# A change to a kernel

A Trainium2 kernel in Tile. Each change is traced through the code before it is run; then its result is given, and at the end why.

## The inputs

From the reference program:

~~~python
kernel_name = 'mk_adj_preln_d4_adj_128_3893f7'
~~~

The reference program's inputs, by name, type and shape:

~~~text
x: float32 [2708, 128]
adj: float32 [2708, 2708]
L1_gnn_msg_w: float32 [128, 256]
L1_gnn_msg_b: float32 [128]
L1_gnn_upd_w: float32 [128, 256]
L1_gnn_upd_b: float32 [128]
L1_gnn_ln_w: float32 [128]
L1_gnn_ln_b: float32 [128]
L2_gnn_W_msg: float32 [128, 128]
L2_gnn_b_msg: float32 [128]
L2_gnn_W_ih: float32 [384, 128]
L2_gnn_W_hh: float32 [384, 128]
L2_gnn_b_ih: float32 [384]
L2_gnn_b_hh: float32 [384]
L3_gnn_ff0_w: float32 [2, 128, 128]
L3_gnn_ff1_w: float32 [2, 128, 128]
L3_gnn_attn_w: float32 [2, 256]
L3_gnn_g1: float32 [128]
L3_gnn_b1: float32 [128]
L3_gnn_g2: float32 [128]
L3_gnn_b2: float32 [128]
~~~

## The kernel

This version passes the check below. Parts that the changes do not touch are left out, as marked.

~~~python
from contextlib import ExitStack
import concourse.bass as bass
import concourse.tile as tile
from concourse import mybir
from concourse._compat import with_exitstack
from concourse.masks import make_identity
F32 = mybir.dt.float32
BF16 = mybir.dt.bfloat16
AF = mybir.ActivationFunctionType
ALU = mybir.AluOpType
AX = mybir.AxisListType
U16 = mybir.dt.uint16
I32 = mybir.dt.int32
U8 = mybir.dt.uint8
PSUM = bass.MemoryType.PSUM
P = 128
N = 2708
D = 128
NT = (N + P - 1) // P
FULL = N // P
TAIL = N - FULL * P
CH = 512
CHUNKS = [(c, min(CH, N - c)) for c in range(0, N, CH)]
# ... lines 24 to 28 left out
NB = (N + JB - 1) // JB
S = 8
E = P
GROUPS = [(t, min(4, NT - t)) for t in range(0, NT, 4)]
# ... lines 33 to 38 left out
def listed_layers(ctx: ExitStack, tc: tile.TileContext, x, adj, w, out, flag):
    nc = tc.nc
    const = ctx.enter_context(tc.tile_pool(name="const", bufs=1))
    small = ctx.enter_context(tc.tile_pool(name="small", bufs=3))
    dram = ctx.enter_context(tc.tile_pool(name="dram", bufs=1, space=bass.MemoryType.DRAM))
    wdram = ctx.enter_context(tc.tile_pool(name="wdram", bufs=2, space=bass.MemoryType.DRAM))
    ps = ctx.enter_context(tc.tile_pool(name="ps", bufs=2, space=PSUM))
    def bank(name):
        return ps.tile([P, CH], F32, tag="ps", name=name)
    xs = const.tile([P, NT, D], F32, name="xs")
    h = const.tile([P, NT, D], F32, name="hs")
    adjT = dram.tile([P, NT, N], F32, name="adjT")
# ... lines 51 to 59 stand in the diff
    def load(pool, name, shape=None):
        t = pool.tile(list(shape or w[name].shape), F32, name=name)
        nc.sync.dma_start(t, w[name])
        return t
    def load_columns(pool, name):
        k = w[name].shape[0] // P
        t = pool.tile([P, k], F32, name=name)
        nc.sync.dma_start(t, w[name].rearrange("(k p) -> p k", p=P), allow_slow_non_contiguous=True)
        return t
    def load_rows(pool, name):
# ... lines 70 to 100 left out
    def turn(dst, p, rows, k, first=0, copy=None):
        for q in range(k):
            m = size(first + q)
            nc.tensor.transpose(p[:, q * P : q * P + m], rows(q)[0:m, :], ident[0:m, 0:m])
        n = span(first, k)[1]
        (copy or nc.vector.tensor_copy)(dst, p[:, 0:n])
    late = ctx.enter_context(tc.tile_pool(name="late", bufs=1))
    lists = ExitStack()
    keep = lists.enter_context(tc.tile_pool(name="keep", bufs=1))
    val = keep.tile([P, NT, NB, S], F32, name="val")
    col = keep.tile([P, NT, NB, S], U16, name="col")
    own = keep.tile([P, NT], F32, name="own")
    total = keep.tile([P, len(GROUPS) + 1, len(GROUPS)], F32, name="total")
    nc.gpsimd.memset(total, 0.0)
    nc.gpsimd.memset(own, 0.0)
    inv = keep.tile([P, NT], F32, name="inv_deg")
# ... lines 117 to 119 left out
    C = 4 * S + R + 1
    count = keep.tile([P, P], F32, name="count")
    nc.gpsimd.iota(count, [[1, P]], base=0, channel_multiplier=0, allow_small_or_imprecise_dtypes=True)
    count_h = keep.tile([P, P], BF16, name="count_h")
    nc.gpsimd.tensor_copy(count_h, count)
    ident_h = keep.tile([P, P], BF16, name="ident_h")
    nc.gpsimd.tensor_copy(ident_h, ident)
    part = keep.tile([P, 1], F32, name="part")
    nc.gpsimd.iota(part, [[0, 1]], base=0, channel_multiplier=1, allow_small_or_imprecise_dtypes=True)
    before = keep.tile([P, P], BF16, name="before")
    nc.gpsimd.tensor_scalar(before, count, part, None, ALU.is_gt)
# ... lines 131 to 137 stand in the diff
    for q in range(2):
        nc.gpsimd.tensor_copy(xb[q][:, :, 4 * S : 4 * S + R], part.unsqueeze(1).to_broadcast([P, NB, R]))
    LATER = NT - 3
    AT_ONCE = 3
    WIDE = 4
    def near_blocks(n):
        return range(n * P // JB, (n * P + size(n) - 1) // JB + 1)
    late_blocks = [(n, b) for n in range(LATER, NT - 1) for b in range(NB) if b not in near_blocks(n)]
    nc.gpsimd.memset(val[:, NT - 1, :, :], 0.0)
    nc.gpsimd.memset(col[:, NT - 1, :, :], 0.0)
    hT = keep.tile([D, N], F32, name="hT1")
    fix = lists.enter_context(tc.tile_pool(name="l1c", bufs=1))
# ... lines 150 to 158 left out
    def turn_rows(g):
        t, k = GROUPS[g]
        c, n = span(t, k)
        turn(hT[:, c : c + n], bank("p_h1"), lambda q: h[:, t + q, :], k, t, nc.scalar.copy)
    def blocks_of(g):
        return 4 * g, min(4, NB - 4 * g)
    def destinations(g):
        b0, bn = blocks_of(g)
        p = bank("p_d")
        pv = p.rearrange("p (b d) -> p b d", b=4)
        for b in range(b0, b0 + bn):
            k = width(b)
            nc.tensor.matmul(pv[0:k, b - b0, :], hT[:, b * JB : b * JB + k], msg_wT[:, 1, :], start=True, stop=True)
        whole = bn if width(b0 + bn - 1) == JB else bn - 1
        state["d", g] = [
            (pv[0:k, q0:q1, :], [d3[0:k, b0 + q0 : b0 + q1, q, :] for q in range(3)], q0, q1, k)
            for q0, q1, k in ((0, whole, JB), (whole, bn, width(NB - 1)))
            if q1 > q0
        ]
        for src, dst, q0, q1, k in state["d", g]:
            nc.scalar.copy(dst[0], src)
    def split_destinations(g):
        rest = d_rest
        for src, dst, q0, q1, k in state.pop(("d", g)):
            r = rest[0:k, q0:q1, :]
            nc.vector.tensor_tensor(r, src, dst[0], ALU.subtract)
            nc.scalar.copy(dst[1], r)
            nc.gpsimd.tensor_tensor(dst[2], r, dst[1], ALU.subtract)
    def sum_rows(t, k):
        for q in range(t, t + k):
            junk = pool.tile([P, D], F32, name="junk")
            nc.scalar.activation(junk, xs[:, q, :], AF.Copy, accum_out=flat[:, 0, q : q + 1])
        v = flat[:, 0, t : t + k]
        nc.gpsimd.tensor_scalar(v, v, -1.0 / D, None, ALU.mult)
    def sum_squares(t, k):
        for q in range(t, t + k):
            junk = pool.tile([P, D], F32, name="junk")
            nc.scalar.activation(
                junk, xs[:, q, :], AF.Square, bias=flat[:, 0, q : q + 1], accum_out=flat[:, 1, q : q + 1]
            )
        shift, ve, rstd, tmp = (flat[:, q, t : t + k] for q in range(4))
        nc.gpsimd.tensor_scalar(ve, ve, 1.0 / D, EPS, ALU.mult, ALU.add)
        nc.gpsimd.tensor_tensor(rstd, ve, minus_half[:, 0:k], ALU.pow)
        nc.gpsimd.tensor_tensor(tmp, rstd, rstd, ALU.mult)
        nc.gpsimd.tensor_tensor(tmp, tmp, ve, ALU.mult)
        nc.gpsimd.tensor_scalar(tmp, tmp, -0.5, 1.5, ALU.mult, ALU.add)
        nc.gpsimd.tensor_tensor(rstd, rstd, tmp, ALU.mult)
        nc.gpsimd.tensor_tensor(shift, shift, rstd, ALU.mult)
    def normal_rows(dst, t, k):
        scale_rows(
            [dst[:, q, 0:D] for q in range(t, t + k)], tiles_of(xs, t, k),
            flat[:, 2, t : t + k], flat[:, 0, t : t + k], AF.Relu,
        )
    RING = 4
    WINDOW = CH + 16 * (len(GROUPS) - 2)
    l0, ending = ExitStack(), ExitStack()
    ordered = ExitStack()
    lastp = ending.enter_context(tc.tile_pool(name="l0z", bufs=1, side="right"))
# ... lines 217 to 225 stand in the diff
    LAST = len(GROUPS) - 1
    last_sums = lastp.tile([P, 2, D + 1], F32, name="sums5")
    cuts, accs, nears = {}, {}, {}
    def window(c):
        return 4 * JB * c, min(CH * (c + 1), N)
    def load_cut(c, s):
        g0, gk = GROUPS[s]
        lo, hi = window(c)
        if c < LAST:
            a = rows_a.tile([P, 4, WINDOW], F32, name="a")
        else:
            a = lastp.tile([P, gk, hi - lo], F32, name=f"z{s}")
        cuts[c, s] = a
        if gk == 4 and (c, s) != (0, 0):
            nc.sync.dma_start(
                a[:, :, 0 : hi - lo], adj[g0 * P : (g0 + 4) * P, lo:hi].rearrange("(t p) e -> p t e", p=P)
            )
            return
        for n in range(g0, g0 + gk):
            m = size(n)
            nc.sync.dma_start(a[0:m, n - g0, 0 : hi - lo], adj[n * P : n * P + m, lo:hi])
    def mask_near(c, s):
        g0, gk = GROUPS[s]
        lo = window(c)[0]
        a = cuts[c, s]
        for n in range(g0, g0 + gk):
            m = size(n)
            for b in near_blocks(n):
                if b // 4 != c:
                    continue
                e, k = b * JB, width(b)
                e0, e1 = max(n * P, e), min(n * P + m, e + k)
                p = lastp if c == LAST else marked
                v = nears[n, b] = p.tile([P, JB], F32, name=f"near{n}_{b}" if c == LAST else "near")
                nc.gpsimd.tensor_copy(v[0:m, 0:k], a[0:m, n - g0, e - lo : e - lo + k])
                nc.gpsimd.tensor_tensor(
                    v[0:m, e0 - e : e1 - e], a[0:m, n - g0, e0 - lo : e1 - lo],
                    offdiag[0:m, e0 - n * P : e1 - n * P], ALU.mult,
                )
    def list_cut(c, s, n):
        m = size(n)
        lo = window(c)[0]
        units = []
        for b in range(4 * c, min(4 * c + 4, NB)):
            if b in near_blocks(n):
                units.append((b, nears.pop((n, b))[0:m, 0 : width(b)]))
            elif n < LATER:
                units.insert(0, (b, cuts[c, s][0:m, n - GROUPS[s][0], b * JB - lo : b * JB - lo + width(b)]))
        for k in range(0, len(units), 2):
            for b, v in units[k : k + 2]:
                nc.vector.max(val[0:m, n, b, :], v)
            for b, v in units[k : k + 2]:
                nc.vector.max_index(col[0:m, n, b, :], val[0:m, n, b, :], v)
    def work_cut(c, s):
        g0, gk = GROUPS[s]
        t0, tk = GROUPS[c]
        i0, iw = span(g0, gk)
# ... lines 283 to 296 stand in the diff
        js = list(range(t0, t0 + tk))
        turns = [js[q : q + 2] for q in range(0, tk, 2)] if gk < 4 == tk else [[j] for j in js]
        for js in turns:
            p = turnp.tile([P, CH], F32, name="p_T")
            k, n = size(js[0]), len(js)
            for i, j in enumerate(js):
                for q in range(gk):
                    m, e = size(g0 + q), j * P - lo
                    nc.tensor.transpose(
                        p[0:k, i * iw + q * P : i * iw + q * P + m], a[0:m, q, e : e + k], ident[0:m, 0:m]
                    )
            aT = turned.tile([P, CH], F32, name="aT")
            nc.scalar.copy(aT[0:k, 0 : n * iw], p[0:k, 0 : n * iw])
# ... lines 310 to 312 left out
            if c > 0 and todo and gk == 4:
# ... lines 314 to 316 left out
        e0, e1 = t0 * P - lo, t0 * P - lo + span(t0, tk)[1]
        whole = gk if gk == 4 else gk - 1
        sign = pool.tile([P, 4, CH], BF16, name="sign")
        nc.scalar.activation(
            sign[:, 0:whole, 0 : e1 - e0], a[:, 0:whole, e0:e1], AF.Sign, accum_out=total[:, s, c : c + 1]
        )
        if whole < gk:
            nc.scalar.activation(
                sign[0:TAIL, whole, 0 : e1 - e0], a[0:TAIL, whole, e0:e1], AF.Sign,
                accum_out=total[0:TAIL, s + 1, c : c + 1],
            )
        if c == s:
# ... lines 329 to 335 stand in the diff
                )
# ... lines 337 to 354 stand in the diff
        for q in range(k):
            nc.scalar.activation(part_x[:, q, :], sums_of(g, q), AF.Identity, scale=inv[:, t + q : t + q + 1])
        nc.gpsimd.tensor_tensor(xs[:, t : t + k, :], xs[:, t : t + k, :], part_x[:, 0:k, :], ALU.add)
    def enter(g):
        t, k = GROUPS[g]
        invert(g)
        for q in range(k):
            m = size(t + q)
            nc.vector.scalar_tensor_tensor(
                xs[0:m, t + q, :], sums_of(g, q)[0:m, :], inv[0:m, t + q : t + q + 1], xs[0:m, t + q, :],
                op0=ALU.mult, op1=ALU.add,
            )
        state["m", g] = moments(tiles_of(xs, t, k), "n1")
    def rows(g):
# ... lines 369 to 376 stand in the diff
        load_cut(0, s)
    nc.vector.tensor_scalar(offdiag, ident, -1.0, 1.0, ALU.mult, ALU.add)
    nc.gpsimd.memset(last_sums, 1.0)
    nc.gpsimd.memset(h0[:, :, D], 1.0)
    state["m", -1] = moments(tiles_of(xs, 0, 4), "n0")
# ... lines 382 to 390 stand in the diff
                [h0[:, q, 0:D] for q in range(4)], tiles_of(xs, 0, 4), *factors(*state.pop(("m", -1))), AF.Relu
# ... lines 392 to 405 stand in the diff
                ((normal_rows, 5),),
# ... lines 407 to 428 stand in the diff
            for v, name in ((upd_b, "upd_b"), (ln_w, "ln_w"), (ln_b, "ln_b"), (msg_b, "msg_b")):
                nc.sync.dma_start(v, w[name].partition_broadcast(P))
        if (c, s) == (2, 3):
            W_msgT, W_ihT, W_hhT = load(late, "W_msgT"), load(late, "W_ihT"), load(late, "W_hhT")
            b_msg, b_ih, b_hh = load_columns(late, "b_msg"), load_columns(late, "b_ih"), load_columns(late, "b_hh")
            ff0T, ff0, ff1T = load(late, "ff0T"), load(late, "ff0"), load(late, "ff1T")
            attn = load_columns(late, "attn")
            gain1, shift1, gain2, shift2 = (load_columns(late, v) for v in ("g1", "b1", "g2", "b2"))
# ... lines 437 to 450 stand in the diff
    gate_b = late.tile([P, 2], F32, name="gate_b")
    half_b = late.tile([P, 1], F32, name="half_b")
    NX = 2 * D + 4
    w_x = late.tile([P, NX], F32, name="w_x")
    def late_weights():
        nc.vector.tensor_tensor(gate_b, b_ih[:, 0:2], b_hh[:, 0:2], ALU.add)
        nc.vector.tensor_scalar(gate_b, gate_b, 0.5, None, ALU.mult)
        nc.vector.tensor_scalar(half_b, b_hh[:, 2:3], 0.5, None, ALU.mult)
        nc.vector.tensor_copy(w_x[:, 0 : 2 * D], ff0T)
# ... lines 460 to 464 left out
    with (
        tc.tile_pool(name="l1i", bufs=2, reuse_waits="tile") as work,
        tc.tile_pool(name="l1w", bufs=1, reuse_waits="tile") as once,
        tc.tile_pool(name="l1s", bufs=4, reuse_waits="tile") as selpool,
        tc.tile_pool(name="l1b", bufs=3, reuse_waits="tile") as three,
        tc.tile_pool(name="l1y", bufs=2, space=PSUM, reuse_waits="tile") as ypool,
        tc.tile_pool(name="l1m", bufs=2, space=PSUM, reuse_waits="tile") as mpool,
        tc.tile_pool(name="l1p", bufs=1, space=PSUM, reuse_waits="tile") as acc,
        tc.tile_pool(name="l1r", bufs=1, space=PSUM, reuse_waits="tile") as rpool,
    ):
        def split(dst, src, rest):
            nc.scalar.copy(dst[0], src)
            nc.vector.tensor_tensor(rest, src, dst[0], ALU.subtract)
            nc.scalar.copy(dst[1], rest)
            nc.gpsimd.tensor_tensor(dst[2], rest, dst[1], ALU.subtract)
        def count_rows(t):
            some = work.tile([P, NB, S], BF16, name="some")
            nc.vector.tensor_scalar(some, val[:, t, :, :], 0.0, None, ALU.is_gt)
            with nc.allow_low_precision("counts up to 8"):
                nc.vector.reduce_sum(rows_n[:, t, :], some, AX.X)
# ... lines 485 to 502 left out
        def list_late(t):
            units = state.pop(("late", t), [])
            for n, b, a in units:
                nc.vector.max(val[0 : size(n), n, b, :], a)
            for n, b, a in units:
                nc.vector.max_index(col[0 : size(n), n, b, :], val[0 : size(n), n, b, :], a)
        WIDE_AT = (len(late_blocks) + AT_ONCE - 1) // AT_ONCE + 1
        pieces = [(b, min(WIDE, NB - 1 - b)) for b in range(0, NB - 1, WIDE)]
        def load_wide():
            cols = state["wide"] = work.tile([P, WIDE, JB], F32, name="cols_a")
            for i, (b, k) in enumerate(pieces):
                nc.sync.dma_start(
                    cols[i * TAIL : (i + 1) * TAIL, 0:k, :],
                    adj[FULL * P : N, b * JB : (b + k) * JB].rearrange("r (b e) -> r b e", e=JB),
                )
        def list_wide():
            cols = state.pop("wide")
            tops = once.tile([P, WIDE, S], F32, name="tops")
            tops_at = once.tile([P, WIDE, S], U16, name="tops_at")
# ... lines 522 to 526 left out
            for i, (b, k) in enumerate(pieces):
                for dst, src in ((val, tops), (col, tops_at)):
# ... lines 529 to 531 left out
        def rank(t):
            p = rpool.tile([P, CH], F32, tag="r", name="p_r")
            nc.tensor.matmul(p[:, 0:NB], before, rows_n[:, t, :], start=True, stop=True)
            nc.vector.tensor_copy(ends[:, t, :], p[:, 0:NB])
            nc.vector.tensor_copy(ends4, p[:, 0:NB].unsqueeze(2).to_broadcast([P, NB, R]))
        def describe(t):
            x = xb[t % 2]
            rest = once.tile([P, NB, S], F32, name="v_r")
            split([x[:, :, q * S : (q + 1) * S] for q in range(3)], val[:, t, :, :], rest)
            nc.gpsimd.tensor_copy(x[:, :, 3 * S : 4 * S], col[:, t, :, :])
            nc.gpsimd.tensor_copy(x[:, :, C - 1], ends[:, t, :])
        def select_rows(t):
# ... lines 544 to 548 left out
        def finish_rows(t):
            sel = state[t]["sel"]
            nc.vector.tensor_tensor(sel, sel, later, ALU.subtract)
        def fetch(t, half):
# ... lines 553 to 560 left out
            nc.scalar.copy(
                st["lead"][:, half * HB : (half + 1) * HB, 0 : R + 1], y[:, :, 4 * S : C]
            )
            if half == 0:
                nc.scalar.copy(st["line"], y[:, 0:HP, 4 * S])
            st["ys"].append(y)
        def place(t):
# ... lines 568 to 571 left out
            hot = once.tile([P, NB, S], F32, name="hot")
            nc.vector.tensor_tensor(
                hot,
                count[:, 0:S].unsqueeze(1).to_broadcast([P, NB, S]),
                slot.unsqueeze(2).to_broadcast([P, NB, S]),
                ALU.is_equal,
            )
            picked = once.tile([P, NB, 4, S], F32, name="picked")
            for half, y in enumerate(st.pop("ys")):
                bs = slice(half * HB, (half + 1) * HB)
                nc.vector.tensor_tensor(
                    picked[:, bs, :, :],
                    y[:, :, 0 : 4 * S].rearrange("p b (q s) -> p b q s", s=S),
                    hot[:, bs, :].unsqueeze(2).to_broadcast([P, HB, 4, S]),
# ... lines 586 to 589 left out
            with nc.allow_low_precision("column numbers"):
                nc.vector.tensor_reduce(where[:, 0:NB], picked[:, :, 3, :], AX.X, ALU.max)
            nc.vector.reduce_sum(value, picked[:, :, 0:3, :], AX.XY)
# ... lines 593 to 610 left out
        def pass_on(t):
            st = state[t]
            p = rpool.tile([P, 2 * CH], BF16, tag="r", name="p_w")
            nc.tensor.transpose(p[:, 0:E], st.pop("where"), ident_h)
            turned = work.tile([NB, E], BF16, name="where_T")
            nc.scalar.copy(turned, p[0:NB, 0:E])
            passed = wdram.tile([NB, E], BF16, name="passed")
            nc.sync.dma_start(passed, turned)
            st["spread"] = once.tile([P, NB, E], BF16, name="spread")
            nc.sync.dma_start(
                st["spread"].rearrange("p b e -> p (b e)"), passed.rearrange("b e -> (b e)").partition_broadcast(P)
            )
        def columns(t):
            st = state[t]
            st["cols"] = work.tile([P, NB, E], BF16, name="cols")
            nc.vector.tensor_scalar(st["cols"], st.pop("spread"), part, None, ALU.is_equal)
# ... lines 627 to 635 left out
        def sources(k):
            if k not in projected:
                project(k)
            pv = projected.pop(k).rearrange("p (t c d) -> p t c d", t=2, c=2)
# ... lines 640 to 644 left out
            if m == P:
                bv = msg_b.unsqueeze(1).unsqueeze(1).to_broadcast([P, 2, 2, D])
                nc.vector.tensor_tensor(sb, pv, bv, ALU.add)
            else:
                for q in range(2):
                    mq = size(2 * k + q)
                    nc.vector.tensor_tensor(sb[0:mq, q, :, :], pv[0:mq, q, :, :], bv[0:mq, :, :], ALU.add)
# ... lines 652 to 692 left out
        def close_tile(t):
# ... lines 694 to 698 left out
            first, k = GROUPS[g]
            if t == first + k - 1:
                p = aggs[g]
                aggs[g] = once.tile([D, 4, P], F32, name="aggT")
                if m < P:
                    nc.scalar.copy(aggs[g][:, 0 : k - 1, :], p[:, 0 : k - 1, :])
                    nc.scalar.copy(aggs[g][:, k - 1, 0:m], p[:, k - 1, 0:m])
                else:
                    nc.scalar.copy(aggs[g][:, 0:k, :], p[:, 0:k, :])
        STEPS = 8
        ups, mixed = {}, {}
        def mix(g):
            t, k = GROUPS[g]
# ... lines 712 to 718 left out
        def update(g, step):
            t, k = GROUPS[g]
            if step == 0:
# ... lines 722 to 726 left out
                pv = mixed.pop(g).rearrange("p (t d) -> p t d", t=4)
                bv = upd_b.unsqueeze(1).to_broadcast([P, 4, D])
                whole = k if size(t + k - 1) == P else k - 1
                nc.vector.tensor_tensor(u[:, 0:whole, :], pv[:, 0:whole, :], bv[:, 0:whole, :], ALU.add)
                if whole < k:
                    nc.vector.tensor_tensor(u[0:TAIL, whole, :], pv[0:TAIL, whole, :], upd_b[0:TAIL, :], ALU.add)
                ups[g] = [u]
            u = ups[g][0]
            rows = tiles_of(u, 0, k)
            if step == 1:
                nc.scalar.activation(u[:, 0:k, :], u[:, 0:k, :], AF.Gelu)
            if step == 2:
                nc.vector.tensor_tensor(u[:, 0:k, :], u[:, 0:k, :], h[:, t : t + k, :], ALU.add)
                ups[g].append(moments(rows, "n1u"))
            if step in (3, 6):
                ups[g].append(factors(*ups[g].pop()))
            if step == 4:
                scale_rows(rows, rows, *ups[g].pop(), AF.Identity)
                for v, op in ((ln_w, ALU.mult), (ln_b, ALU.add)):
                    nc.gpsimd.tensor_tensor(u[:, 0:k, :], u[:, 0:k, :], v.unsqueeze(1).to_broadcast([P, k, D]), op)
            if step == 5:
                nc.vector.tensor_tensor(xs[:, t : t + k, :], xs[:, t : t + k, :], u[:, 0:k, :], ALU.add)
                ups[g].append(moments(tiles_of(xs, t, k), "n2"))
            if step == 7:
                scale_rows(tiles_of(h, t, k), tiles_of(xs, t, k), *ups[g].pop(), AF.Relu)
                ups.pop(g)
        def updates(t):
            for g, (first, k) in enumerate(GROUPS):
# ... lines 755 to 758 left out
        def period(t, between=()):
# ... lines 760 to 763 left out
            for k in range(GB):
# ... lines 765 to 768 left out
                if k == 0 and c:
                    pass_on(t + 1)
                if k == 1 and a:
                    rank(t + 3)
                if k == 1 and last:
                    gather(t - 1, GB - 2)
                elif k in (3, 5) and now:
# ... lines 776 to 781 left out
                elif k in (3, 5) and now:
                    gather(t, k - 2)
                if k == 1:
                    if now and t % 2 == 0 and t + 2 < NT:
                        project(t // 2 + 1)
                    for g, (first, n) in enumerate(GROUPS):
# ... lines 788 to 791 left out
                if k == 1 and a:
                    describe(t + 3)
                if k == 2:
                    if now and t % 2 == 0 and t + 2 < NT:
                        sources(t // 2 + 1)
                    if a:
                        select_rows(t + 3)
                    if now and t + 4 < NT:
                        count_rows(t + 4)
# ... lines 801 to 803 left out
                if k == 3 and c:
                    columns(t + 1)
                if k == 3 and b:
                    place(t + 2)
                if k == 4 and a:
                    finish_rows(t + 3)
                if k == 4:
                    load_late(t + 1)
                    if t + 1 == WIDE_AT:
                        load_wide()
                if k == GB - 1:
                    list_late(t)
                    if t == WIDE_AT:
                        list_wide()
        def fetch_both(t):
            for half in range(2):
                fetch(t, half)
# ... lines 821 to 844 stand in the diff
        for step, n in ((put_values, 0), (put_rest, 0), (finish_rows, 2)):
            step(n)
        if True:
            period(0)
            for t in range(1, NT + 1):
                period(t)
            for t in range(NT + 1, NT + 1 + STEPS):
                updates(t)
        ordered.close()
        puts.close()
        SETS = len(GROUPS) + 1
        lost = fix.tile([P, 4, NT], F32, name="lost1")
        nc.vector.reduce_sum(lost[:, 0, :], rows_n, AX.X)
        nc.vector.tensor_scalar(lost[:, 1, :], own, 0.0, None, ALU.is_gt)
# ... lines 859 to 862 left out
        nc.vector.reduce_sum(
            found[:, 0 : SETS - 2], lost[:, 0, 0 : NT - 2].rearrange("p (s t) -> p s t", t=4), AX.X
        )
        nc.vector.tensor_copy(found[:, SETS - 2 : SETS], lost[:, 0, NT - 2 : NT])
        nc.vector.reduce_sum(there, total, AX.X)
        nc.vector.tensor_tensor(there, there, found, ALU.not_equal)
        nc.vector.reduce_sum(flag, there, AX.X)
        over = fix.tile([P, 2], F32, name="over1")
        many = once.tile([P, NT, NB], BF16, tag="picked", name="many")
        nc.vector.tensor_tensor(many, ends, rows_n, ALU.add)
        nc.vector.tensor_scalar(many, many, float(E), None, ALU.is_gt)
        nc.vector.reduce_sum(over[:, 0:1], many, AX.XY)
        nc.vector.tensor_scalar(many, val[:, :, :, S - 1], 0.0, None, ALU.is_gt)
        nc.vector.reduce_sum(over[:, 1:2], many, AX.XY)
# ... lines 877 to 879 left out
    l3 = ctx.enter_context(tc.tile_pool(name="l3", bufs=1))
# ... lines 881 to 895 left out
    accs = ctx.enter_context(tc.tile_pool(name="l23p", bufs=1, space=PSUM))
# ... lines 897 to 921 left out
    def products(run, numbers, pool, ahead, before=None):
# ... lines 923 to 952 left out
    def banks_of(run, numbers):
        return [
            accs.tile([P, CH], F32, tag=f"acc{b}", name="att")[:, 0 : 3 * (D + 1)].rearrange("p (s d) -> p s d", s=3)
            for b in numbers[0 : (2 * run[1] + 2) // 3]
        ]
    def in_place(run, banks):
        r0, rn = run
        sums = [banks[s // 3][:, s % 3, :] for s in range(2 * rn)]
        inv3 = out_pool.tile([P, 2 * MOST], F32, name="inv3")
        for k in range(2):
            for q0, q1 in ((0, rn - 1), (rn - 1, rn)):
                m, s = size(r0 + q1 - 1), k * rn
                if q1 > q0:
                    nc.vector.reciprocal(
                        inv3[0:m, s + q0 : s + q1], banks[s // 3][0:m, (s + q0) % 3 : (s + q1 - 1) % 3 + 1, D]
                    )
        return sums, inv3, False
    def evacuate(run, banks):
# ... lines 971 to 977 left out
        while s < 2 * rn:
# ... lines 979 to 982 left out
            elif s + k - 1 in tails:
                k -= 1
            copy = nc.vector.tensor_copy if s // 3 % 3 == 2 else nc.scalar.copy
            copy(res[0:m, s : s + k, :], banks[s // 3][0:m, s % 3 : s % 3 + k, :])
            s += k
        nc.vector.reciprocal(inv3[:, 0 : 2 * rn], res[:, 0 : 2 * rn, D])
        return [res[:, s, :] for s in range(2 * rn)], inv3, True
    def close(run, sums, first):
        res, inv3, whole = sums
# ... lines 992 to 1004 left out
        rows = tiles_of(att, 0, n)
        mv = moments(rows, "n4")
        yield 4.5
        scale_rows(rows, rows, *factors(*mv), AF.Identity)
# ... lines 1009 to 1031 left out
        nc.gpsimd.tensor_scalar(less[:, 0:k0, :], xs[:, t0 : t0 + k0, :], -1.0, None, ALU.add)
# ... lines 1033 to 1043 left out
    def close_run(run, sums, apart=9):
        for first in range(0, run[1], 2):
            follow(close(run, sums, first))
            yield apart
    with (
        tc.tile_pool(name="l2a", bufs=3) as apool,
        tc.tile_pool(name="l2g", bufs=1) as pool,
        tc.tile_pool(name="l2z", bufs=2) as zpool,
        tc.tile_pool(name="l3v", bufs=4) as vpool,
        tc.manual_schedule(),
    ):
        def aggregate(t0, k0, pa, j0):
            c, n = span(t0, k0)
            jn = min(PIECE, NT - j0)
            a = apool.tile([P, PIECE, CH], F32, name="a2")
# ... lines 1059 to 1063 left out
            nc.vector.tensor_scalar(mask[:, j0 : j0 + most, c : c + n], a[:, 0:most, 0:n], 0.0, None, ALU.is_gt)
            if most < jn:
                m = size(j0 + most)
                nc.gpsimd.tensor_scalar(
                    mask[0:m, j0 + most, c : c + n], a[0:m, most, 0:n], 0.0, None, ALU.is_gt
                )
            for j in range(j0, j0 + jn):
# ... lines 1071 to 1074 left out
                spend(n / CH)
                advance()
        def finish_chunk(t0, k0, pa):
            c, n = span(t0, k0)
            u = n / CH
            aggc = pool.tile([D, CH], F32, tag="t2", name="aggc")
            nc.scalar.copy(aggc[:, 0:n], pa[:, 0:n])
            hc = zpool.tile([D, CH], F32, name="hc")
            turn(hc[:, 0:n], bank("p_h2"), lambda q: h[:, t0 + q, :], k0, t0, nc.scalar.copy)
# ... lines 1084 to 1091 left out
            msg = pool.tile([D, CH], F32, name="msg")
            nc.scalar.activation(msg[:, 0:n], p[:, 0:n], AF.Relu, bias=b_msg[:, 0:1])
            prz = [accs.tile([P, CH], F32, tag=f"acc{2 + k}", name="p_rz") for k in range(2)]
            ph = accs.tile([P, CH], F32, tag="acc4", name="p_hn")
            pi = accs.tile([P, CH], F32, tag="acc5", name="p_in")
            nc.tensor.matmul(ph[:, 0:n], W_hhT[:, 2 * D : 3 * D], hc[:, 0:n], start=True, stop=True)
            half_n = pool.tile([D, CH], F32, tag="t1", name="half_n")
# ... lines 1099 to 1101 left out
            gate = pool.tile([D, 2, CH], F32, name="gate")
# ... lines 1103 to 1107 left out
            nn = pool.tile([D, CH], F32, tag="t2", name="nn")
# ... lines 1109 to 1114 left out
            y = pool.tile([D, CH], F32, tag="t1", name="y2")
# ... lines 1116 to 1125 left out
            for q0, q1, m in ((0, whole, P), (whole, k0, TAIL)):
                if q1 > q0:
                    xv = xs[0:m, t0 + q0 : t0 + q1, :]
                    pv = p[0:m, q0 * D : q1 * D].rearrange("p (q d) -> p q d", d=D)
                    nc.vector.tensor_tensor(xv, xv, pv, ALU.add)
            x_rows, h_rows = tiles_of(xs, t0, k0), tiles_of(h3, t0, k0)
# ... lines 1132 to 1140 left out
            zT = zpool.tile([D, CH], F32, name="z3T")
# ... lines 1142 to 1147 left out
            for q in range(k0):
# ... lines 1149 to 1155 left out
                nc.scalar.copy(score[0:m, t, :], p[0:m, 2 * D : NX])
# ... lines 1157 to 1171 left out
            nc.scalar.copy(turned[0 : 2 * k0, :], p[0 : 2 * k0, 0:P])
# ... lines 1173 to 1180 left out
        for g, (t0, k0) in enumerate(GROUPS):
            pa = accs.tile([P, CH], F32, tag=f"acc{g % 2}", name="p_agg")
# ... lines 1183 to 1190 left out
    out_pool = ctx.enter_context(tc.tile_pool(name="l3o", bufs=2))
    wide = out_pool.tile([P, 2, NT * 4], F32, name="wide")
    sv = score.rearrange("p t c -> p (t c)")
    nc.vector.tensor_scalar(wide[:, 0, :], sv, LIMIT, None, ALU.is_gt)
    nc.vector.tensor_scalar(wide[:, 1, :], sv, -LIMIT, None, ALU.is_lt)
    over = out_pool.tile([P, 1], F32, name="over3")
    nc.vector.reduce_sum(over, wide, AX.XY)
# ... lines 1198 to 1201 left out
    with tc.tile_pool(name="l3w", bufs=5) as wpool, tc.manual_schedule():
# ... lines 1203 to 1212 left out
def dense_layers(ctx: ExitStack, tc: tile.TileContext, x, adj, w, out):
    nc = tc.nc
    const = ctx.enter_context(tc.tile_pool(name="const", bufs=1))
    small = ctx.enter_context(tc.tile_pool(name="small", bufs=4))
    ps = ctx.enter_context(tc.tile_pool(name="ps", bufs=2, space=PSUM))
    def bank(name):
        return ps.tile([P, CH], F32, tag="ps", name=name)
    xs = const.tile([P, NT, D], F32, name="xs")
    hs = const.tile([P, NT, D + 1], F32, name="hs")
    h = hs[:, :, 0:D]
    nc.vector.memset(xs[:, NT - 1, :], 0.0)
    nc.vector.memset(hs[:, :, D : D + 1], 1.0)
    nc.sync.dma_start(xs[:, 0:FULL, :], x[0 : FULL * P, :].rearrange("(t p) d -> p t d", p=P))
    nc.sync.dma_start(xs[0:TAIL, FULL, :], x[FULL * P : N, :])
# ... lines 1227 to 1255 left out
    def layer_norm(dst, src, groups, relu=False, gain=None, shift=None):
        with tc.tile_pool(name="ln", bufs=1) as pool:
# ... lines 1258 to 1261 left out
            nc.vector.reduce_sum(mean, src, AX.X)
# ... lines 1263 to 1265 left out
            nc.vector.reduce_sum(var, sq, AX.X)
            nc.vector.tensor_scalar(var, var, 1.0 / D, EPS, ALU.mult, ALU.add)
            nc.scalar.activation(tmp, var, AF.Sqrt)
            nc.vector.reciprocal(rstd, tmp)
# ... lines 1270 to 1276 left out
            elif gain is None:
# ... lines 1278 to 1282 left out
    def rows_to_T(dst, rows):
        for t0 in range(0, NT, 4):
            p = bank("p_rT")
            ts_ = range(t0, min(t0 + 4, NT))
            for k, t in enumerate(ts_):
                nc.tensor.transpose(p[:, k * P : k * P + size(t)], rows[0 : size(t), t, :], ident[0 : size(t), 0 : size(t)])
            c = min(4 * P, N - t0 * P)
            nc.vector.tensor_copy(dst[:, t0 * P : t0 * P + c], p[:, 0:c])
    def block_T(dst, src, n, evacuate):
        for t0 in range(0, NT, 4):
# ... lines 1293 to 1296 left out
            pv = p.rearrange("p (k n) -> p k n", n=P)
            whole = sum(size(t) == P for t in ts_)
            evacuate(dst[:, t0 : t0 + whole, 0:n], pv[:, 0:whole, 0:n])
            if whole < len(ts_):
                evacuate(dst[0:TAIL, FULL, 0:n], pv[0:TAIL, whole, 0:n])
    layer_norm(h, xs, NT, relu=True)
    with tc.tile_pool(name="l0", bufs=3) as pool, tc.tile_pool(name="l0p", bufs=6, space=PSUM) as acc:
        G = 3
        for e0 in range(0, NT, G):
# ... lines 1306 to 1308 left out
            for n0 in range(0, FULL, 7):
# ... lines 1310 to 1313 left out
            nc.sync.dma_start(a[0:TAIL, FULL, 0:cw], adj[FULL * P : N, c0 : c0 + cw])
            accs = [acc.tile([P, D + 1], F32, tag="acc", name="acc0") for _ in es]
            for n in range(NT):
                for k, e in enumerate(es):
                    nc.tensor.matmul(
                        accs[k][0 : size(e), :],
# ... lines 1320 to 1324 left out
            for k, e in enumerate(es):
# ... lines 1326 to 1328 left out
                nc.vector.reciprocal(inv, accs[k][0:m, D : D + 1])
# ... lines 1330 to 1332 left out
                nc.vector.scalar_tensor_tensor(
                    xs[0:m, e, :], accs[k][0:m, 0:D], inv, xs[0:m, e, :], op0=ALU.mult, op1=ALU.add
                )
    layer_norm(h, xs, NT, relu=True)
    with tc.tile_pool(name="l1", bufs=1) as keep:
        hT = keep.tile([D, N], F32, name="hT1")
        sT = keep.tile([D, N], F32, name="sT")
        dT = keep.tile([D, N], F32, name="dT")
        agg = keep.tile([D, 2, N], F32, name="agg1")
# ... lines 1342 to 1349 left out
        with (
            tc.tile_pool(name="l1a", bufs=1) as apool,
            tc.tile_pool(name="l1s", bufs=2) as spool,
            tc.tile_pool(name="l1r", bufs=3) as rpool,
            tc.tile_pool(name="l1g", bufs=3) as gpool,
            tc.tile_pool(name="l1p", bufs=2, space=PSUM) as bpool,
        ):
            for t in range(NT):
# ... lines 1358 to 1365 left out
                for r0 in range(0, m, 4):
                    rows = rpool.tile([P, N], BF16, name="rows")
                    for q in range(4):
                        nc.sync.dma_start(rows[32 * q : 32 * q + 3, :], parts[r0 + q : r0 + q + 1, :, :])
                    for q in range(4):
# ... lines 1371 to 1373 left out
                        for s in range(2):
                            b = bpool.tile([P, 3 * CH], F32, name="b")
                            for c in range(0, HALF, CH):
                                n = min(CH, HALF - c)
                                nc.tensor.matmul(
                                    b[:, c : c + n],
                                    ones[32 * q : 32 * q + 3, :],
                                    rows[32 * q : 32 * q + 3, s * HALF + c : s * HALF + c + n],
# ... lines 1382 to 1390 left out
        u = keep.tile([P, NT, D], F32, name="u1")
# ... lines 1392 to 1400 left out
        layer_norm(u, u, NT, gain=ln_w, shift=ln_b)
        nc.vector.tensor_tensor(xs, xs, u, ALU.add)
    layer_norm(h, xs, NT, relu=True)
    with tc.tile_pool(name="l2", bufs=1) as keep:
        hT = keep.tile([D, N], F32, name="hT2")
        aggT = keep.tile([D, N], F32, name="agg2")
        rows_to_T(hT, h)
        bias = keep.tile([P, 2], F32, name="bias2")
        nc.vector.tensor_tensor(bias, b_ih[:, 0:2], b_hh[:, 0:2], ALU.add)
        with (
            tc.tile_pool(name="l2a", bufs=3) as apool,
            tc.tile_pool(name="l2t", bufs=2) as tpool,
            tc.tile_pool(name="l2p", bufs=2, space=PSUM) as acc,
        ):
            for t in range(NT):
# ... lines 1416 to 1419 left out
                block_T(aT, a, m, nc.vector.tensor_copy if t % 2 else nc.scalar.copy)
# ... lines 1421 to 1425 left out
        with tc.tile_pool(name="l2g", bufs=2) as pool, tc.tile_pool(name="l2q", bufs=1, space=PSUM) as gates:
            for c, n in CHUNKS:
# ... lines 1428 to 1430 left out
                msg = pool.tile([P, CH], F32, name="msg")
                nc.scalar.activation(msg[:, 0:n], p[:, 0:n], AF.Relu, bias=b_msg[:, 0:1])
                rz = []
                for k in range(2):
                    p = gates.tile([P, CH], F32, name=f"p_rz{k}")
                    nc.tensor.matmul(p[:, 0:n], W_ihT[:, k * D : (k + 1) * D], msg[:, 0:n], start=True, stop=False)
                    nc.tensor.matmul(p[:, 0:n], W_hhT[:, k * D : (k + 1) * D], hc, start=False, stop=True)
                    gate = pool.tile([P, CH], F32, name=f"gate{k}")
# ... lines 1439 to 1441 left out
                pi = gates.tile([P, CH], F32, name="p_in")
                nc.tensor.matmul(pi[:, 0:n], W_ihT[:, 2 * D : 3 * D], msg[:, 0:n], start=True, stop=True)
                ph = gates.tile([P, CH], F32, name="p_hn")
                nc.tensor.matmul(ph[:, 0:n], W_hhT[:, 2 * D : 3 * D], hc, start=True, stop=True)
                nn = pool.tile([P, CH], F32, name="nn")
# ... lines 1447 to 1451 left out
                y = pool.tile([P, CH], F32, name="y2")
# ... lines 1453 to 1455 left out
                for k in range((n + P - 1) // P):
# ... lines 1457 to 1460 left out
                    nc.vector.tensor_tensor(xs[0:m, t, :], xs[0:m, t, :], p[0:m, 0:D], ALU.add)
    layer_norm(h, xs, NT, relu=True)
    with tc.tile_pool(name="l3", bufs=1) as keep:
        hh = keep.tile([P, NT, 2, D], F32, name="hh")
        dst = keep.tile([P, 2, N], F32, name="dst")
        src = keep.tile([P, 2, NT], F32, name="src")
        att = keep.tile([P, NT, 2, D], F32, name="att")
        nc.vector.memset(att[:, NT - 1, :, :], 0.0)
        with tc.tile_pool(name="l3n", bufs=1) as pre:
# ... lines 1470 to 1478 left out
            for k in range(2):
                hhT = pre.tile([D, N], F32, name="hhT")
                for c, n in CHUNKS:
# ... lines 1482 to 1485 left out
                    nc.scalar.copy(hhT[:, c : c + n], p[:, 0:n])
                spread = pre.tile([P, P], F32, name="spread")
                nc.vector.tensor_copy(spread, attn[:, 2 * k + 1 : 2 * k + 2].to_broadcast([P, P]))
                for c, n in CHUNKS:
                    p = bank("p_sd")
                    nc.tensor.matmul(p[:, 0:n], spread, hhT[:, c : c + n], start=True, stop=True)
# ... lines 1492 to 1499 left out
        with (
            tc.tile_pool(name="l3a", bufs=2) as apool,
            tc.tile_pool(name="l3e", bufs=3) as epool,
            tc.tile_pool(name="l3t", bufs=2) as tpool,
            tc.tile_pool(name="l3p", bufs=2, space=PSUM) as acc,
        ):
            for t in range(NT):
# ... lines 1507 to 1512 left out
                for k in range(2):
# ... lines 1514 to 1519 left out
                    nc.vector.reduce_max(top, ev, AX.X)
# ... lines 1521 to 1526 left out
                    nc.vector.reciprocal(inv, total)
                    eT = tpool.tile([P, NT, P], F32, name="eT")
                    block_T(eT, e, m, nc.scalar.copy)
# ... lines 1530 to 1540 left out
        with tc.tile_pool(name="l3o", bufs=3) as pool:
            for t in range(NT):
# ... lines 1543 to 1563 left out
                nc.vector.scalar_tensor_tensor(
                    xs[0:m, t, :], el[0:m, 0:D], 0.5, xs[0:m, t, :], op0=ALU.mult, op1=ALU.add
                )
                nc.sync.dma_start(out[t * P : t * P + m, :], xs[0:m, t, :])
def kernel(**inputs):
# ... lines 1569 to 1607 left out
    with tile.TileContext(nc) as tc:
        with tc.tile_pool(name="flag", bufs=1) as pool:
# ... lines 1610 to 1612 left out
            with tc.tile_pool(name="flagp", bufs=1, space=PSUM) as one:
# ... lines 1614 to 1623 left out
~~~

## The check

Each version is built for the chip and then run in the instruction-level simulator with its race detector on. The run must end, and the outputs must be finite and agree with the reference within bounds. A version can fail by a data race, a semaphore race, a deadlock, NaN or inf, wrong values, a read of memory that it has not written, or a refusal by the build. The simulator fills memory that was never written with NaN and refuses most reads of bytes that still belong to an earlier tile. Tile gives a tile its slot at its first write; tiles of one tag take their slots in the order in which the code first writes them, while other ready work may be reordered; a deadlock over slots is found when the kernel is built.

## Change 1, to the kernel above

~~~diff
--- before.py
+++ after.py
@@ -51,9 +51,8 @@
     nc.vector.memset(xs[:, NT - 1, :], 0.0)
     nc.sync.dma_start(xs[:, 0:4, :], x[0 : 4 * P, :].rearrange("(t p) d -> p t d", p=P))
     def load_rest():
-        for t, k in GROUPS[1:-1]:
+        for t, k in ((4, 8), (12, FULL - 12)):
             nc.sync.dma_start(xs[:, t : t + k, :], x[t * P : (t + k) * P, :].rearrange("(t p) d -> p t d", p=P))
-        nc.sync.dma_start(xs[:, FULL - 1, :], x[(FULL - 1) * P : FULL * P, :])
         nc.sync.dma_start(xs[0:TAIL, FULL, :], x[FULL * P : N, :])
     ident = const.tile([P, P], F32, name="ident")
     make_identity(nc, ident)
@@ -131,7 +130,7 @@
     ends4 = keep.tile([P, NB, R], BF16, name="ends4")
     rows_n = keep.tile([P, NT, NB], BF16, name="rows_n")
     ends = keep.tile([P, NT, NB], BF16, name="ends")
-    some4 = keep.tile([P, 4, NB, S], BF16, name="some4")
+    some4 = keep.tile([P, 3, NB, S], BF16, name="some4")
     later = keep.tile([P, NB, E], BF16, name="later")
     nc.gpsimd.memset(later, 0.0)
     xb = [keep.tile([P, NB, C], BF16, name=f"xb{q}") for q in range(2)]
@@ -217,9 +216,9 @@
     rows_a = l0.enter_context(tc.tile_pool(name="l0", bufs=RING))
     once0 = l0.enter_context(tc.tile_pool(name="l0h", bufs=1))
     pool = l0.enter_context(tc.tile_pool(name="l0k", bufs=2))
-    marked = l0.enter_context(tc.tile_pool(name="l0n", bufs=6))
+    marked = l0.enter_context(tc.tile_pool(name="l0n", bufs=8))
     turned = l0.enter_context(tc.tile_pool(name="l0t", bufs=7))
-    sump = l0.enter_context(tc.tile_pool(name="l0p", bufs=2, space=PSUM))
+    sump = l0.enter_context(tc.tile_pool(name="l0p", bufs=4, space=PSUM))
     turnp = l0.enter_context(tc.tile_pool(name="l0q", bufs=2, space=PSUM))
     h0 = once0.tile([P, NT, D + 1], F32, name="h0")
     offdiag = once0.tile([P, P], F32, name="offdiag")
@@ -283,14 +282,16 @@
         lo = window(c)[0]
         a = cuts[c, s]
         if s == 0:
-            accs[c] = sump.tile([P, 2 * CH], F32, name="sums")
-        pv = accs[c].rearrange("p (b x) -> p b x", b=2)[:, :, 0 : 2 * (D + 1)].rearrange("p b (q d) -> p b q d", q=2)
+            accs[c] = [
+                sump.tile([P, CH], F32, name="sums")[:, 0 : 2 * (D + 1)].rearrange("p (q d) -> p q d", q=2)
+                for _ in range(0, tk, 2)
+            ]
         def products(n):
             m = size(n)
             for q in range(tk):
                 k, e = size(t0 + q), (t0 + q) * P - lo
                 nc.tensor.matmul(
-                    pv[0:k, q // 2, q % 2, :], a[0:m, n - g0, e : e + k], h0[0:m, n, :],
+                    accs[c][q // 2][0:k, q % 2, :], a[0:m, n - g0, e : e + k], h0[0:m, n, :],
                     start=(n == 0 and q % 2 == 0), stop=(n == NT - 1), skip_group_check=True,
                 )
         todo = list(range(g0, g0 + gk))
@@ -329,7 +330,7 @@
             for q in range(gk):
                 m = size(g0 + q)
                 e = (g0 + q) * P - lo
-                dg = marked.tile([P, P], F32, name="dg", bufs=4)
+                dg = marked.tile([P, P], F32, name="dg", bufs=2)
                 nc.gpsimd.tensor_tensor(dg[0:m, 0:m], a[0:m, q, e : e + m], ident[0:m, 0:m], ALU.mult)
                 nc.scalar.activation(
                     dg[0:m, 0:m], dg[0:m, 0:m], AF.Copy, accum_out=own[0:m, g0 + q : g0 + q + 1]
@@ -337,18 +338,13 @@
     def invert(g):
         t, k = GROUPS[g]
         r = inv[:, t : t + k]
-        if k == 4:
-            sums = accs[g].rearrange("p (b x) -> p b x", b=2)[:, :, 0 : 2 * (D + 1)]
-            sums = sums.rearrange("p b (q d) -> p b q d", q=2)[:, :, :, D]
-            nc.vector.reciprocal(r.rearrange("p (b q) -> p b q", b=2), sums)
-        else:
-            nc.vector.reciprocal(r, last_sums[:, 0:k, D])
+        for b in range(0, k, 2):
+            sums = last_sums if g == LAST else accs[g][b // 2]
+            nc.vector.reciprocal(r[:, b : b + 2], sums[:, :, D])
         nc.vector.tensor_scalar(lim[:, 0:k], r, FMAX, None, ALU.min)
         nc.vector.scalar_tensor_tensor(r, r, FMAX, lim[:, 0:k], op0=ALU.is_le, op1=ALU.mult)
     def sums_of(g, q):
-        if g == LAST:
-            return last_sums[:, q, 0:D]
-        return accs[g][:, q // 2 * CH + q % 2 * (D + 1) : q // 2 * CH + q % 2 * (D + 1) + D]
+        return (last_sums if g == LAST else accs[g][q // 2])[:, q % 2, 0:D]
     def spread(g):
         t, k = GROUPS[g]
         part_x = pool.tile([P, 4, D], F32, bufs=1, name="part_x")
@@ -369,8 +365,6 @@
         t, k = GROUPS[g]
         scale_rows(tiles_of(h, t, k), tiles_of(xs, t, k), *factors(*state.pop(("m", g))), AF.Relu)
     ordered.enter_context(tc.manual_schedule())
-    nc.vector.memset(xs[:, NT - 1, :], 0.0)
-    nc.sync.dma_start(xs[:, 0:4, :], x[0 : 4 * P, :].rearrange("(t p) d -> p t d", p=P))
     load_cut(0, 0)
     load_rest()
     for s in range(1, RING):
@@ -382,9 +376,9 @@
     for q in range(2):
         nc.gpsimd.memset(wheres[q], 0.0)
     order = [(c, s) for c in range(LAST) for s in range(len(GROUPS))]
+    mask_near(0, 0)
     for i, (c, s) in enumerate(order):
         g0, gk = GROUPS[s]
-        mask_near(c, s)
         list_cut(c, s, g0)
         if i == 0:
             scale_rows(
@@ -392,14 +386,20 @@
             )
         for n in range(g0 + 1, g0 + gk):
             list_cut(c, s, n)
-        work_cut(c, s)
+        if c > 0 and s == 0:
+            invert(c - 1)
+        if i + 1 < len(order):
+            mask_near(*order[i + 1])
         if i > 0 and i - 1 + RING < len(order):
             load_cut(*order[i - 1 + RING])
-        if c == LAST - 1:
+        if c == LAST - 2:
             load_cut(LAST, s)
+        if i == 0:
+            sum_rows(*GROUPS[1])
+        work_cut(c, s)
         if c == 0:
             for stage, g in (
-                ((sum_rows, 1), (sum_rows, 2), (sum_squares, 1), (sum_rows, 3), (sum_squares, 2), (normal_rows, 1)),
+                ((sum_rows, 2), (sum_squares, 1), (sum_rows, 3), (sum_squares, 2), (normal_rows, 1)),
                 ((sum_rows, 4), (sum_squares, 3), (normal_rows, 2)),
                 ((sum_rows, 5), (sum_squares, 4), (normal_rows, 3)),
                 ((sum_squares, 5), (normal_rows, 4)),
@@ -407,22 +407,22 @@
                 (),
             )[s]:
                 stage(h0, *GROUPS[g]) if stage is normal_rows else stage(*GROUPS[g])
-        elif s == 0:
-            invert(c - 1)
+        elif s == 1:
+            spread(c - 1)
         elif s == 2:
-            spread(c - 1)
+            sum_rows(*GROUPS[c - 1])
         elif s == 3:
-            sum_rows(*GROUPS[c - 1])
+            sum_squares(*GROUPS[c - 1])
         elif s == 4:
-            sum_squares(*GROUPS[c - 1])
+            normal_rows(h, *GROUPS[c - 1])
         elif s == 5:
-            normal_rows(h, *GROUPS[c - 1])
+            turn_rows(c - 1)
         if c > 1 and s == 0:
-            turn_rows(c - 2)
-        if c > 1 and s == 1:
             destinations(c - 2)
-        if c > 1 and s == 3:
+        if c > 1 and s == 2:
             split_destinations(c - 2)
+        if c == LAST - 1 and s > 0:
+            work_cut(LAST, s - 1)
         if (c, s) == (0, 3):
             nc.sync.dma_start(msg_wT, w["msg_wT"])
             nc.sync.dma_start(upd_wT, w["upd_wT"])
@@ -437,14 +437,10 @@
             nc.gpsimd.tensor_copy(src_self[:, 0, :], msg_wT[:, 0, :])
             nc.gpsimd.tensor_tensor(src_self[:, 1, :], msg_wT[:, 0, :], msg_wT[:, 1, :], ALU.add)
     enter(LAST - 1)
-    for s in range(len(GROUPS)):
-        work_cut(LAST, s)
-        if s == 1:
-            turn_rows(LAST - 2)
-        if s == 3:
-            destinations(LAST - 2)
+    destinations(LAST - 2)
+    work_cut(LAST, LAST)
     for q, k in ((0, P), (1, TAIL)):
-        nc.scalar.copy(last_sums[0:k, q, :], accs[LAST][0:k, q * (D + 1) : (q + 1) * (D + 1)])
+        nc.scalar.copy(last_sums[0:k, q, :], accs[LAST][0][0:k, q, :])
     for s in range(len(GROUPS)):
         mask_near(LAST, s)
     l0.close()
@@ -821,24 +817,24 @@
         def put_rest(t):
             for k in range(1, GB):
                 put_more(t, k)
-        def list_last(s):
-            g0, gk = GROUPS[s]
-            for n in range(g0, g0 + gk):
-                list_cut(LAST, s, n)
-        def count_first(_):
-            nc.vector.tensor_scalar(some4, val[:, 0:4, :, :], 0.0, None, ALU.is_gt)
+        def list_last(n):
+            list_cut(LAST, n // 4, n)
+        def count_next(_):
+            nc.vector.tensor_scalar(some4, val[:, 1:4, :, :], 0.0, None, ALU.is_gt)
             with nc.allow_low_precision("counts up to 8"):
-                nc.vector.reduce_sum(rows_n[:, 0:4, :], some4, AX.X)
+                nc.vector.reduce_sum(rows_n[:, 1:4, :], some4, AX.X)
         def close_lists(_):
             ending.close()
         puts = ExitStack()
         for step, n in (
-            (list_last, 0), (count_first, 0), (rank, 0), (rows, 4), (select_rows, 0), (describe, 0), (turn_rows, 4),
-            (list_last, 1), (finish_rows, 0), (fetch_both, 0), (split_destinations, 3), (enter, 5), (rank, 1),
-            (destinations, 4), (select_rows, 1), (place, 0), (pass_on, 0), (sources, 0), (split_destinations, 4),
-            (rows, 5), (describe, 1), (list_last, 2), (turn_rows, 5), (destinations, 5), (finish_rows, 1),
-            (fetch_both, 1), (columns, 0), (split_destinations, 5), (place, 1), (rank, 2), (select_rows, 2),
-            (list_last, 3), (describe, 2), (list_last, 4), (list_last, 5), (close_lists, 0),
+            (list_last, 0), (count_rows, 0), (rank, 0), (list_last, 1), (select_rows, 0), (describe, 0), (rows, 4),
+            (list_last, 2), (list_last, 3), (count_next, 0), (turn_rows, 4), (split_destinations, 3),
+            (finish_rows, 0), (fetch_both, 0), (rank, 1), (destinations, 4), (enter, 5), (place, 0), (pass_on, 0),
+            (sources, 0), (select_rows, 1), (split_destinations, 4), (rows, 5), (describe, 1),
+            *((list_last, n) for n in range(4, 10)), (columns, 0), (turn_rows, 5), (destinations, 5),
+            (finish_rows, 1), (fetch_both, 1), (rank, 2), (split_destinations, 5), (place, 1), (select_rows, 2),
+            *((list_last, n) for n in range(10, 16)), (describe, 2), *((list_last, n) for n in range(16, NT)),
+            (close_lists, 0),
         ):
             step(n)
         putpool = puts.enter_context(tc.tile_pool(name="l1q", bufs=2, reuse_waits="tile"))
~~~

### Trace

1. Hunks in order.
- `load_rest`: three group DMAs plus a one-tile DMA become `(4, 8)` and `(12, FULL - 12)`.
- `some4` shrinks to 3 row tiles.
- `near` goes to 8 slots and `dg` to 2. `sump` goes from 2 two-bank slots to 4 one-bank slots.
- `accs[c]` becomes a list of one-bank views. `products`, `invert`, `sums_of` and the last copy follow.
- A second memset of `xs[:, NT - 1]` and a second DMA of `xs[:, 0:4]` go.
- `mask_near` runs one cut ahead, `load_cut` moves before `work_cut`, and `invert` before it too. The z cuts load at c = 3.
- Row stages shift by one or two s. `work_cut(LAST, 0..4)` moves into c = 4.
- The opening sequence lists per row tile, with `count_rows(0)` and `count_next`.

2. Constants. N = 2708, so NT = 22, FULL = 21, TAIL = 20, six groups, the last (20, 2), LAST = 5. JB is in a left-out line. `window(4)` spans 2560 - 16*JB and WINDOW is 512 + 64 = 576, which fits JB = 124. Then NB = 22.

3. Is every row of `xs` still written before it is read? The first hunk keeps as context `nc.vector.memset(xs[:, NT - 1, :], 0.0)` and the DMA of `xs[:, 0:4, :]`. The new loads cover tiles 4..11 and 12..20, since FULL - 12 = 9, and `xs[0:TAIL, FULL, :]` follows. The deleted lines were repeats, so partitions 20..127 of tile 21 still hold zeros.

4. PSUM space. `sump` has 4 slots of [P, 512] F32, one bank each, `turnp` 2 and `ps` 2, which makes 8 banks. That is exactly the 8 banks per partition. Each view uses 2*129 = 258 of 512 floats.

5. Does accumulation survive the split into two tiles? `start=(n == 0 and q % 2 == 0)` is true at q = 0 for tile 0 and q = 2 for tile 1. The Trainium skill's PSUM page says a first matmul clears the bits of its whole bank over the written quadrants, so q = 1 and q = 3 find clear bits and overwrite, and later n add. One start per bank, issued before its neighbour's, is one of the idioms that page allows. For c = 5, q = 0 covers 128 partitions and q = 1 writes 20 partitions in columns 129..257; nothing else uses those columns.

6. Who holds the four `sums` slots? First writes go c0: 0,1; c1: 2,3; c2: 0,1; c3: 2,3; c4: 0,1; c5: 2.
- `accs[2]` needs `accs[0]` freed. Its readers are `invert(0)` at (1,0) and `spread(0)` at (1,1), both before `work_cut(2, 0)`.
- `accs[4]` needs `accs[2]`, read last at (3,1).
- `accs[5]` is first written by `work_cut(LAST, 0)` inside (4,1). Is `accs[3]` still wanted? `invert(3)` came at (4,0), and `elif s == 1: spread(c - 1)` stands above `if c == LAST - 1 and s > 0: work_cut(LAST, s - 1)` in that same trip. The slot is released earlier in program order.
- `enter(4)` after the loop reads slots 0,1, which nothing takes again.
No cycle appears, and no engine reads a bank that another group is filling.

7. `invert` shapes. For k = 4, b = 0 and 2: `r[:, b : b + 2]` is [P, 2] and `sums[:, :, D]` is [P, 2]. For g = 5 only b = 0, with `last_sums` [P, 2, 129], memset to 1.0 and then overwritten from `accs[LAST][0][0:k, q, :]`. `sums_of(5, q)` gives q % 2 = 0, 1. A VectorE reciprocal with one PSUM input is legal.

8. Does `mask_near` one ahead read an unloaded cut? Trip i reads cut i+1. Cuts 0..3 are loaded before the loop, and trip i loads cut i+3, so cut i+1 was requested at trip i-2 or before. The last trip is guarded by `i + 1 < len(order)`. `mask_near(0, 0)` starts the chain, and the (LAST, s) masks keep their own loop before `l0.close()`.

9. Near slots. Group (0,0) has blocks 0,1 / 1,2 / 2,3 / 3 (block 4 falls to c = 1), which is 7 tiles. (4,4) also has 7. The call for i+1 follows all `list_cut` calls of trip i, so at most 7 live against 8 slots. Could GpSimd wait on itself? It waits only on DVE listing of trip i and the DMA of cut i+1, whose slot depends on trip i-3.

10. `dg` with 2 slots: the third q waits for the ACT copy of the first, written just after its GpSimd multiply. ACT at that point needs only earlier work. Space: 6+4 slots before, 8+2 now, with near equal sizes, so no growth.

11. Does the earlier `load_cut` overwrite a cut in use? At trip i it takes the slot of cut i-1, whose last readers are in `work_cut(i - 1)`, already written. The (LAST, s) tiles have their own names `z{s}`, loaded at c = 3 and first read at (4,1).

12. Layer-0 rows. `sum_rows(1)` moves to i = 0 before `work_cut`, and `sum_squares(1)` and `normal_rows(1)` follow after it. At s = 1 come sum 4, squares 3, normal 2, as before. So `h0` group s+1 is ready before `work_cut(0, s + 1)`.

13. Later rows. For c: invert s 0, spread s 1, sums s 2, squares s 3, `normal_rows(h, ...)` s 4, `turn_rows(c - 1)` s 5. Then `destinations(c - 2)` in the next c at s 0 reads hT columns up to 495, 991, 1487, all turned. After the loop `destinations(3)` reads 1488..1983, all turned by (4,5). `msg_wT` was requested at (0,3). The `ps` banks: one `p_d` is held to s = 2, and `turn_rows` takes the other at s = 5.

14. Opening sequence. `list_last(n)` with s = n // 4 matches `GROUPS[s][0]`. Indices 0, 1, 2, 3, 4..9, 10..15, 16..21 cover all 22. For n = 19 only near block 20 exists, for 20 blocks 20 and 21, for 21 block 21. `count_rows(0)` follows `list_last(0)`; `count_next` writes `rows_n[:, 1:4]` from `val[:, 1:4]`, three tiles as `some4` has, after 1..3 are listed. `period(0)` goes on with `count_rows(4)`, and row 4 is listed by then.

15. Hazards in the new order. `ends4` is rewritten by `rank(1)` after `select_rows(0)`, and by `rank(2)` after `select_rows(1)`. `xb[0]` is rewritten by `describe(2)` after `fetch_both(0)`. `ypool` has 2 slots: both halves of 0 are popped by `place(0)` before `fetch_both(1)`. `p_d` of 3 is split before `destinations(4)`, with `turn_rows(4)` taking the other bank. `enter(5)` precedes `rows(5)`, `turn_rows(5)`, `destinations(5)` and `close_lists`. The bodies of `select_rows` and `fetch` are partly left out; they do not change.

16. Weighing. No printed line gives a fault. The riskiest new access is `work_cut(LAST, 0)` in (4,1) taking the bank of `accs[3][0]`; `spread(c - 1)` above it in the same trip closes it. The forecast is a pass, with the residue in unseen lines of `work_cut` and the slot order of small pools.

Verdict before the run: it passes the check (chance of passing: 90 in 100).

### Result

The version passed the check. It also gave the right result on a Trainium2 chip.

## Why change 1 passed

A near version produced NaN or inf:

~~~text
NonfiniteError: p_h1_931 has 65536 nan elements, 100%
~~~

From that version to this one:

~~~diff
--- before.py
+++ after.py
@@ -416,5 +416,5 @@
         elif s == 4:
             normal_rows(h, *GROUPS[c - 1])
-        else:
+        elif s == 5:
             turn_rows(c - 1)
         if c > 1 and s == 0:
~~~

The place that could most easily break is the stage chain for c > 0. The change takes `invert(c - 1)` out of it, to `if c > 0 and s == 0:`, so the chain has no arm for s = 0. The arms are now s = 1 to 4, and `elif s == 5:` guards `turn_rows(c - 1)`. It therefore runs once per c, after `normal_rows(h, *GROUPS[c - 1])` at s = 4 has written the rows of `h` that it transposes.

In the near version the last arm was `else:`, which also catches s = 0. At (1, 0) `turn_rows(0)` would transpose `h[:, 0:4]` into `p_h1`. At that point `h` has no printed writer: layer 0 normalises into `h0`, and group 0 enters `h` only at (1, 4). Never-written SBUF is NaN, and a transpose of four 128-row tiles fills the bank: 128 × 512 = 65536, the count and the 100% in "p_h1_931 has 65536 nan elements, 100%". The message names no trip; (1, 0) is likely.

The rule, a tile row must be written before it is read, comes from the check, and here its NaN fill showed the breach; the order comes from the code.

The trace in hindsight. The forecast was right. Step 13 decided it: it places `normal_rows` at s 4 and `turn_rows` at s 5 for each c, and so closes the real risk, though step 16 names the PSUM reuse by `work_cut(LAST, 0)` as riskiest.

Step 1 is false twice. "three group DMAs plus a one-tile DMA": `GROUPS[1:-1]` holds (4,4), (8,4), (12,4) and (16,4), so four. "Row stages shift by one or two s": for groups 0 to 2, spread, sums, squares, normal, turn, destinations and split each come exactly one trip earlier. Neither touches the verdict.

Step 2 derived JB = 124 from `WINDOW`, with its own line left out; step 15 leans on bodies of `select_rows` and `fetch` that are left out. The pass settles the doubts over slots and over those bodies for this version.

To carry over. When a change takes one arm out of an if/elif chain that schedules pipeline stages, list every index value that now falls to the last arm, and check that what that arm reads has been written by then.
